# A change to a kernel

A Trainium2 kernel in raw Bass. Each change is traced through the code before it is run; then its result is given, and at the end why.

## The inputs

From the reference program:

~~~python
kernel_name = 'mk_seq_postln_d1_jaxref_r8_b17c87'
_drawn_inputs = setup_inputs
def setup_inputs(seed: int=0):
    np.random.seed(seed)
    _w = jnp.asarray
    def _L0_attn_setup():
        import jax, jax.numpy as jnp
        import numpy as np
        B, N, D = (8, 128, 512)
        H = 8
        HEAD_DIM = D // H
        E = HEAD_DIM // H
        key = jax.random.key(seed)
        ks = jax.random.split(key, 7)
        s = 0.02
        return {'x': jax.random.normal(ks[0], (B, N, D), dtype=jnp.float32), 'Wqk_w': jax.random.normal(ks[1], (2 * HEAD_DIM, D), dtype=jnp.float32) * s, 'Wqk_b': jnp.zeros((2 * HEAD_DIM,), dtype=jnp.float32), 'Wv_w': jax.random.normal(ks[2], (HEAD_DIM, D), dtype=jnp.float32) * s, 'Wv_b': jnp.zeros((HEAD_DIM,), dtype=jnp.float32), 'Wo_w': jax.random.normal(ks[3], (D, HEAD_DIM), dtype=jnp.float32) * s, 'Wo_b': jnp.zeros((D,), dtype=jnp.float32)}
    _L0_attn_in = _L0_attn_setup()
    def _L0_ffn_setup():
        import jax, jax.numpy as jnp
        import numpy as np
        H = 512
        I = 1792
        G = 128
        def dequant(q, s, g=G):
            O, In = q.shape
            return (q.reshape(O, In // g, g).astype(s.dtype) * s[:, :, None]).reshape(O, In)
        key = jax.random.key(seed)
        ks = jax.random.split(key, 7)
        x = jax.random.normal(ks[0], (2, 256, H), dtype=jnp.float32)
        def mk_qlinear(kq, ksc, out_d, in_d):
            q = jax.random.randint(kq, (out_d, in_d), -8, 8, dtype=jnp.int32)
            s = jax.random.uniform(ksc, (out_d, in_d // G), dtype=jnp.float32, minval=0.005, maxval=0.02)
            return (q, s)
        gate_q, gate_s = mk_qlinear(ks[1], ks[2], I, H)
        up_q, up_s = mk_qlinear(ks[3], ks[4], I, H)
        down_q, down_s = mk_qlinear(ks[5], ks[6], H, I)
        return {'x': x, 'gate_q': gate_q, 'gate_s': gate_s, 'up_q': up_q, 'up_s': up_s, 'down_q': down_q, 'down_s': down_s}
    _L0_ffn_in = _L0_ffn_setup()
    _d = {'L0_attn_x': _L0_attn_in['x'], 'L0_attn_Wqk_w': _L0_attn_in['Wqk_w'], 'L0_attn_Wqk_b': _L0_attn_in['Wqk_b'], 'L0_attn_Wv_w': _L0_attn_in['Wv_w'], 'L0_attn_Wv_b': _L0_attn_in['Wv_b'], 'L0_attn_Wo_w': _L0_attn_in['Wo_w'], 'L0_attn_Wo_b': _L0_attn_in['Wo_b'], 'L0_ffn_gate_q': _L0_ffn_in['gate_q'], 'L0_ffn_gate_s': _L0_ffn_in['gate_s'], 'L0_ffn_up_q': _L0_ffn_in['up_q'], 'L0_ffn_up_s': _L0_ffn_in['up_s'], 'L0_ffn_down_q': _L0_ffn_in['down_q'], 'L0_ffn_down_s': _L0_ffn_in['down_s']}
    _x0 = _d['L0_attn_x']
    _d['L0_attn_x'] = jax.random.normal(jax.random.fold_in(jax.random.key(seed), 1), (2, 1024, 512), dtype=_x0.dtype)
    del _x0
    return _d
def setup_inputs(seed=0):
    import zlib
    import numpy as np
    out = dict(_drawn_inputs(seed))
    spreads = {'L0_attn_Wqk_b': (0.0, 0.8), 'L0_attn_Wv_b': (0.0, 0.8), 'L0_attn_Wo_b': (0.0, 0.1)}
    factors = {'L0_attn_Wqk_w': 8.0, 'L0_attn_Wv_w': 8.0, 'L0_attn_Wo_w': 8.0}
    for name, (base, spread) in spreads.items():
        noise = np.random.default_rng([zlib.crc32(name.encode()), seed]).standard_normal(out[name].shape)
        drawn = base * np.exp(spread * noise) if base else spread * noise
        out[name] = jnp.asarray(drawn.astype(out[name].dtype))
    for name, factor in factors.items():
        out[name] = (out[name] * factor).astype(out[name].dtype)
    return out
~~~

## The kernel

This version passes the check below. Parts that the changes do not touch are left out, as marked.

~~~python
from contextlib import ExitStack
import numpy as np
import concourse.bass as bass
from concourse import mybir
ALU = mybir.AluOpType
ACT = mybir.ActivationFunctionType
F32 = mybir.dt.float32
F16 = mybir.dt.float16
I32 = mybir.dt.int32
AX = mybir.AxisListType
P = 128
B, N, D = 2, 1024, 512
T = B * N
H, E = 8, 8
HD = H * E
I = 1792
C = D // P
G = I // P
TB = 512
NB = T // TB
BT = TB // P
KT = N // P
KR = 96
TH = H // 2
ROWS = P // 2
MROW = 4 * E
PARTS = 4 * (1 + N // TB)
VC = 32
HG = 4
NG = H // HG
STEPS = NG * KT
ALL = NB * STEPS
FG = HG * BT * 2
FIRST = NB * NG * FG
AHEAD = FG + 8
TILES = NB * G
LAG = 3
NM = 6
HELD = 4
TINY = 2.0 ** -62
EPS = 1e-5
MINUS_ONES = float(np.array([0xBC00BC00], np.uint32).view(np.float32)[0])
def build(nc, x, xT, wqkT, bqk, wvT, bv, woT, gq, gs, uq, us, dq, ds, out):
    ctx = ExitStack()
    with ctx:
        def sb(name, shape, dt):
            return ctx.enter_context(nc.sbuf_tensor(name, shape, dt))
        def sem(name):
            return ctx.enter_context(nc.semaphore(name))
# ... lines 50 to 67 left out
        x1 = sb("x1", [P, T // P, D], F32)
# ... lines 69 to 92 left out
        still = sb("still", [P, TB], F16)
        avt = sb("avt", [P, 2, TB], F32)
        att = sb("att", [P, BT, KR], F32)
        attT = sb("attT", [KR, TB], F32)
        rec = sb("rec", [P, BT, HG], F32)
        mxh = sb("mxh", [P, 2, HG * BT, 2], F32)
        mx = sb("mx", [P, 2, HG * BT], F32)
        mres = sb("mres", [P, HG * BT], F32)
        mp = sb("mp", [P, 2, 3 * HG * BT], F16)
        mrows = sb("mrows", [3 * HG * BT, 2, P], F16)
# ... lines 103 to 107 left out
        ps = ctx.enter_context(nc.psum_tensor("ps", [P, 8, TB], F32))
        bank = [ps[:, k, :] for k in range(8)]
        AVB = 6
        VTB = (3, AVB)
        gbank, ubank = (bank[4], bank[7]), (bank[5], bank[6])
        RING = (4, 5, 7)
# ... lines 114 to 118 left out
        s_x = [sem(f"x_loaded{b}") for b in range(B)]
# ... lines 120 to 123 left out
        s_fill = sem("stack1_filled")
# ... lines 125 to 144 left out
        s_rf = sem("ring_full")
        s_rr = {"dve": sem("ring_read_by_dve"), "act": sem("ring_read_by_act")}
        s_mxc = sem("maxima_combined")
        s_msp = sem("maxima_split")
        s_mrow = sem("max_parts_ready")
        s_mld = [sem(f"max_rows_in_stack{g}") for g in range(NG)]
# ... lines 151 to 160 left out
        s_x1 = sem("x1_ready")
# ... lines 162 to 176 left out
        s_res = sem("result_ready")
        s_out = sem("output_stored")
        block = ctx.enter_context(nc.Block())
        def ring_at(n):
            first = [("first", AHEAD + 4 * n + j, 0) for j in range(4) if AHEAD + 4 * n + j < FIRST]
            other = []
            f, r = divmod(n + 2, KT)
            if r == 0 and f < NB * NG:
                other.append(("M", f, 0))
            f, r = divmod(n - 9, KT)
            if r == 0 and 0 <= f:
                other.append(("avT", f, 0))
            u, r = divmod(n - STEPS, STEPS)
            if 0 <= u < NB - 1:
                if r == 2:
                    other.append(("attT", u, 0))
                if r in WO_AT:
                    other.append(("wo", u, WO_AT.index(r)))
            return first + other
        WO_AT = (4, 7, 10, 13)
        before = [("first", n, 0) for n in range(AHEAD)]
        before.insert(FG + 2, ("M", 0, 0))
        tail = [("avT", NB * NG - 1, 0), ("attT", NB - 1, 0)] + [("wo", NB - 1, k) for k in range(BT)]
        ring_order = before + [use for n in range(ALL) for use in ring_at(n)]
        BEFORE_TAIL = len(ring_order)
        ring_order = ring_order + tail
        ring_index = {use: i for i, use in enumerate(ring_order)}
        def ring_bank(*use):
            i = ring_index[use]
            return bank[RING[i % 3] if i < BEFORE_TAIL else (i - BEFORE_TAIL) % C]
        def ring_count(*use):
            return ring_index[use] + 1
        def reader(use):
            return "act" if use[0] in ("attT", "wo") else "dve"
        read_counts = []
        for i, use in enumerate(ring_order):
            read_counts.append(1 + sum(reader(other) == reader(use) for other in ring_order[:i]))
        def wait_read(engine, *use):
            engine.wait_ge(s_rr[reader(use)], read_counts[ring_index[use]])
        def wait_ring_read(engine, end):
            for name in ("dve", "act"):
                engine.wait_ge(s_rr[name], sum(reader(use) == name for use in ring_order[:end]))
        placed = [use for t in range(TH) for use in ((1, 0, t), (0, 0, t), (1, 1, t))] + [(0, 1, t) for t in range(TH)]
        PUT = (0, 1, AVB)
        def half_slots(kind, part):
            return slice(part, part + 3, 2) if kind == 0 else slice(2 * part, 2 * part + 2)
        def place_rows(engine, jj):
            for kind in range(2):
                for part in range(2):
                    for slot in range(4)[half_slots(kind, part)]:
                        r, at = ROWS * jj + E * slot, kind * HD + jj * HD // 2
                        src = (high, low)[part][at:at + HD // 2, :]
                        if kind:
                            engine.dma_start(ks[1][r:r + E, :, :], src).then_inc(s_stk1[jj], 16)
                            continue
                        for k in range(N // TB):
                            engine.dma_start(qs[1][r:r + E, k, :, :], src[:, k * TB:(k + 1) * TB])\
                                .then_inc(s_stk1[jj], 16)
# ... lines 235 to 241 left out
        def slots_of_periods():
            slots, turns, t = {}, {}, 0
            ring = {0: [[tail[0]], [], [tail[1]], []], 1: [[use] for use in tail[2:6]]}
            for p in range(2 * TILES):
                slots[p] = [[("ring", *use) for use in uses] for uses in ring.get(p, [[]] * C)]
                if p < HELD or len(turns) == NB:
                    continue
                if t and t % G == 0 and t // G - 1 not in turns:
                    blk = t // G - 1
                    turns[blk] = p
                    slots[p] = [[], [("turn", blk, 0)], [("turn", blk, 1)], [("turn", blk, 2), ("turn", blk, 3)]]
                elif t < TILES and t + LAG <= p:
                    two = t + LAG < p and t % G < G - 1
                    downs = [("down", t + k, c) for k in range(1 + two) for c in range(C)]
                    slots[p] = [downs[k * (1 + two):(k + 1) * (1 + two)] for k in range(C)]
                    t += 1 + two
            return slots, turns
        slots, turns = slots_of_periods()
        PERIODS = max(p for p in slots if any(slots[p])) + 1
        def apply_by_dve(u):
            return u >= NB - 2
        def down_by_act(c):
            return c < C - 1
        @block.sync
        def _(sp):
            def load_xt(b):
                for k in range(2):
                    if b == 0 and k == 0:
                        sp.dma_start(wqk_s[:], wqkT).then_inc(s_wqk, 16)
                    for c in range(C):
                        q0 = (2 * b + k) * TB
                        sp.dma_start(xt[k][:, c, :], xT[c, :, q0:q0 + TB]).then_inc(s_xt[k][c], 16)
                    if b == 0 and k == 0:
                        sp.dma_start(bqk_s[:], bqk).then_inc(s_bqk, 16)
            load_xt(0)
            sp.dma_start(wv_s[:], wvT).then_inc(s_wv, 16)
            sp.dma_start(bv_s[:], bv).then_inc(s_wv, 16)
            sp.wait_ge(s_proj, 3)
            load_xt(1)
            sp.dma_start(wo_s[:], woT).then_inc(s_wo, 16)
            def max_rows(f):
                u, g = divmod(f, NG)
                sp.wait_ge(s_rr["dve"], read_counts[ring_index["M", f, 0]])
                sp.wait_ge(s_rf, ring_count("first", (f + 1) * FG - 1, 0))
                b, k = divmod(u, N // TB)
                for jj in range(2):
                    r = ROWS * jj + MROW
                    sp.dma_start(qs[b][r:r + 3, k, 2 * g:2 * g + 2, :],
                                 mrows[6 * BT * jj:6 * BT * (jj + 1), f % 2, :]).then_inc(s_mld[g], 16)
            max_rows(0)
            sp.dma_start(gs_s[:], gs).then_inc(s_sc, 16)
            sp.dma_start(us_s[:], us).then_inc(s_sc, 16)
            sp.dma_start(ds_s[:], ds).then_inc(s_sc, 16)
            sp.wait_ge(s_low, 3)
            sp.wait_ge(s_fill, 6)
            place_rows(sp, 1)
            max_rows(1)
            sp.dma_start(x1[:, 0:8, :], x[0:8].rearrange("t p n -> p t n")).then_inc(s_x[0], 16)
            max_rows(2)
            max_rows(3)
            for jj in range(2):
                sp.wait_ge(s_stk1[jj], 16 * PARTS)
            sp.wait_ge(s_vt, B)
            sp.dma_start(x1[:, 8:16, :], x[8:16].rearrange("t p n -> p t n")).then_inc(s_x[1], 16)
            def turn_x1(u):
                for t in range(BT):
                    sp.wait_ge(s_lo, BT * u + t + 1)
                    if u >= 2 and t == 0:
                        sp.wait_ge(s_av, (u - 1) * 2 * STEPS)
                    sp.dma_start_transpose(x1t[u][:, t, :, :], split[:, t, :, :].rearrange("p s d -> p (s d)"))\
                        .then_inc(s_x1t[u], 16)
            for f in range(4, NB * NG):
                max_rows(f)
                if f in (4, 6, 7):
                    turn_x1((4, 6, 7).index(f))
            turn_x1(NB - 1)
            for blk in range(NB - 1):
                sp.wait_ge(s_res, BT * (blk + 1))
                sp.dma_start(out[blk * BT:(blk + 1) * BT].rearrange("t p n -> p t n"),
                             x1[:, blk * BT:(blk + 1) * BT, :]).then_inc(s_out, 16)
            for t in range(T // P - BT, T // P):
                sp.wait_ge(s_res, t + 1)
                sp.dma_start(out[t], x1[:, t, :]).then_inc(s_out, 16)
            sp.wait_ge(s_out, 16 * (NB - 1 + BT))
        @block.gpsimd
        def _(pool):
            nc.gpsimd.memset(ident[:], 0.0).then_inc(s_id, 1)
            pool.wait_ge(s_id, 1)
            nc.gpsimd.affine_select(out=ident[:], in_=ident[:], compare_op=ALU.not_equal, fill=1.0, base=0,
                                    pattern=[[-1, P]], channel_multiplier=1).then_inc(s_id, 1)
            nc.gpsimd.memset(kbias[:], 0.0).then_inc(s_fill, 1)
            nc.gpsimd.memset(onerow[:], 1.0).then_inc(s_pick, 1)
            nc.gpsimd.memset(pick[:].bitcast(F32), 0.0).then_inc(s_pick, 1)
            pool.wait_ge(s_fill, 1)
# ... lines 336 to 347 left out
            for jj in range(2):
                r = ROWS * jj + MROW
                nc.gpsimd.memset(kbias[r:r + 3, :], -1.0).then_inc(s_fill, 1)
            pool.wait_ge(s_fill, 3)
            nc.gpsimd.memset(stack[1][:].bitcast(F32), 0.0).then_inc(s_fill, 1)
            pool.wait_ge(s_fill, 4)
            for jj in range(2):
                r = ROWS * jj + MROW
                nc.gpsimd.memset(stack[1][r:r + 3, TH * N:].bitcast(F32), MINUS_ONES).then_inc(s_fill, 1)
            def inverse(n, tiles=slice(0, BT)):
                pool.wait_ge(s_st, n + 1)
                nc.gpsimd.tensor_scalar(veps[:, tiles], mv[:, tiles, 1], EPS, None, ALU.add).then_inc(s_ve, 1)
                pool.wait_ge(s_ve, n + 1)
                nc.gpsimd.tensor_tensor(rstd[:, tiles], veps[:, tiles], mhalf[:, tiles], ALU.pow).then_inc(s_rstd, 1)
            for c in range(C):
                pool.wait_ge(s_xt[1][c], 32)
            for c in range(C):
                pool.dma_start(wg[:, c, :], gq[c]).then_inc(s_gu, 16)
                pool.dma_start(wu[:, c, :], uq[c]).then_inc(s_gu, 16)
            pool.wait_ge(s_high, 4)
            pool.wait_ge(s_fill, 6)
            pool.wait_ge(s_put, len(placed))
            nc.gpsimd.tensor_tensor(low, qkf, high, ALU.subtract).then_inc(s_low, 1)
            pool.wait_ge(s_low, 3)
            place_rows(pool, 0)
            for g in range(0, G, G // 2):
                pool.dma_start(wd[:, g:g + G // 2, :], dq[g:g + G // 2].rearrange("g p n -> p g n"))\
                    .then_inc(s_dq, 16)
            def x1_parts(u, t):
                n = BT * u + t
                pool.wait_ge(s_x1, n + 1)
                if u and t == 0:
                    pool.wait_ge(s_x1t[u - 1], 16 * BT)
                nc.gpsimd.tensor_copy(split[:, t, 0, :], x1[:, n, :]).then_inc(s_hi, 1)
                pool.wait_ge(s_hi, n + 1)
                nc.gpsimd.tensor_tensor(split[:, t, 1, :], x1[:, n, :], split[:, t, 0, :], ALU.subtract)\
                  .then_inc(s_lo, 1)
            def apply(n, done, tiles=range(BT)):
                pool.wait_ge(s_rstd, n + 1)
                for t in tiles:
                    x1_t = x1[:, (n % NB) * BT + t, :]
                    nc.gpsimd.tensor_scalar(x1_t, x1_t, mv[:, t, 0:1], rstd[:, t:t + 1], ALU.subtract, ALU.mult)\
                      .then_inc(done, 1)
            def add_attention(u, t):
                n = BT * u + t
                if t == 0:
                    pool.wait_ge(s_x[u * TB // N], 16)
                wait_read(pool, "wo", u, t)
                nc.gpsimd.tensor_tensor(x1[:, n, :], wob[:, t, :], x1[:, n, :], ALU.add).then_inc(s_add, 1)
            for u in range(NB - 1):
                for t in range(BT):
                    add_attention(u, t)
                inverse(u)
                if not apply_by_dve(u):
                    apply(u, s_x1)
                    for t in range(BT):
                        x1_parts(u, t)
            def inner_parts(t):
                pool.wait_ge(s_us[t % 2], C * (t // 2 + 1))
                if t >= NM:
                    pool.wait_ge(s_df[C - 1], t - NM + 1)
                nc.gpsimd.tensor_copy(mparts[:, 0, t % NM, :], sg[t % 2]).then_inc(s_mh, 1)
                pool.wait_ge(s_mh, t + 1)
                nc.gpsimd.tensor_tensor(mparts[:, 1, t % NM, :], sg[t % 2], mparts[:, 0, t % NM, :], ALU.subtract)\
                  .then_inc(s_ml, 1)
            for t in range(BT):
                add_attention(NB - 1, t)
            for p in range(PERIODS):
                if 2 <= p < TILES + 2:
                    inner_parts(p - 2)
                if 5 <= p < 5 + BT:
                    x1_parts(NB - 2, p - 5)
                if p == 10:
                    inverse(NB - 1)
                if 11 <= p < 11 + BT:
                    x1_parts(NB - 1, p - 11)
                for blk in range(NB - 1):
                    if p == turns[blk] + 3:
                        inverse(NB + blk)
                    if turns[blk] + 3 <= p < turns[blk] + 3 + BT:
                        apply(NB + blk, s_res, [p - turns[blk] - 3])
            for k in range(BT):
                inverse(2 * NB - 1 + k, slice(k, k + 1))
        @block.scalar
        def _(act):
            def project_qk(b):
                for k in range(2):
                    act.wait_ge(s_proj, 3 * b + k + 1)
                    if b and k == 0:
                        act.wait_ge(s_low, 2)
                    nc.scalar.activation(qkf[:, k * TB:(k + 1) * TB], bank[k], ACT.Identity, bias=bqk_s[:])\
                      .then_inc(s_projr, 1)
            def project_v(b):
                act.wait_ge(s_proj, 3 * b + 3)
                if b:
                    act.wait_ge(s_vt, b)
                else:
                    act.wait_ge(s_wv, 32)
                nc.scalar.activation(vtmp, bank[2], ACT.Identity, bias=bv_s[:]).then_inc(s_projr, 1)
            def high_parts(b):
                act.wait_ge(s_unit, 3 * b + 3)
                if b:
                    act.wait_ge(s_put, len(placed))
                for k in range(2):
                    cols = slice(k * TB, (k + 1) * TB)
                    if b:
                        nc.scalar.activation(qkf[:, cols], qkf[:, cols], ACT.Copy, scale=unit[:, b:b + 1])\
                          .then_inc(s_scaled, 1)
                        act.wait_ge(s_scaled, k + 1)
                        nc.scalar.activation(high[:, cols], qkf[:, cols], ACT.Copy).then_inc(s_high, 1)
                    else:
                        nc.scalar.activation(high[:, cols], qkf[:, cols], ACT.Copy, scale=unit[:, b:b + 1])\
                          .then_inc(s_high, 1)
            def keep(n):
                kind, k, t = placed[n]
                act.wait_ge(s_put, n + 1)
                if kind:
                    nc.scalar.activation(ks[0][:, t, k * TB:(k + 1) * TB], bank[PUT[n % 3]], ACT.Identity,
                                         bias=kbias[:]).then_inc(s_kept, 1)
                else:
                    nc.scalar.activation(qs[0][:, k, t, :], bank[PUT[n % 3]], ACT.Copy).then_inc(s_kept, 1)
            def exps(n):
                for pair in range(2):
# ... lines 471 to 476 left out
                                         scale=gamma[:, n // (ALL // B):n // (ALL // B) + 1]).then_inc(s_exp, 1)
            def av_out(f):
                act.wait_ge(s_av, (f + 1) * KT)
                if f >= 2:
                    act.wait_ge(s_rf, ring_count("avT", f - 2, 0))
                nc.scalar.activation(avt[:, f % 2, :], bank[AVB], ACT.Copy).then_inc(s_ave, 1)
            def wo_out(u, t):
                act.wait_ge(s_rf, ring_count("wo", u, t))
                if u:
                    act.wait_ge(s_add, BT * (u - 1) + t + 1)
                nc.scalar.activation(wob[:, t, :], ring_bank("wo", u, t), ACT.Copy).then_inc(s_rr["act"], 1)
            def att_out(u):
                act.wait_ge(s_rf, ring_count("attT", u, 0))
                nc.scalar.activation(attT[:], ring_bank("attT", u, 0)[0:KR, :], ACT.Copy).then_inc(s_rr["act"], 1)
            def ring_use(kind, u, k):
                if kind == "attT":
                    att_out(u)
                if kind == "wo":
                    wo_out(u, k)
            act.wait_ge(s_const, 1)
            nc.scalar.activation(warm[:], mhalf[:, 0:1], ACT.Identity)
            act.wait_ge(s_bqk, 16)
            project_qk(0)
            high_parts(0)
            act.wait_ge(s_fill, 3)
            for n in range(3):
                keep(n)
            project_v(0)
            for n in range(3, len(placed)):
                keep(n)
            project_qk(1)
            project_v(1)
            high_parts(1)
            for n in range(ALL):
                exps(n)
                if n and n % KT == 0:
                    av_out(n // KT - 1)
                for use in ring_at(n):
# ... lines 515 to 518 left out
            def scale_gate(t, c):
                act.wait_ge(s_gf[t % 2], C * (t // 2) + c + 1)
                nc.scalar.activation(gbank[t % 2], gbank[t % 2], ACT.Copy, scale=gr[:, t % G, c:c + 1])\
                  .then_inc(s_gs[t % 2], 1)
            def silu(t):
                act.wait_ge(s_gf[t % 2], C * (t // 2 + 1))
                if t >= 2:
                    act.wait_ge(s_ml, t - 1)
                nc.scalar.activation(sg[t % 2], gbank[t % 2], ACT.Silu, scale=gs_s[:, t % G, C - 1:C])\
                  .then_inc(s_gs[t % 2], 1)
# ... lines 529 to 538 left out
            def slot(p, k):
                for what, *args in slots[p][k]:
                    if what == "ring":
                        ring_use(*args)
                    if what == "down" and down_by_act(args[1]):
                        down_out(*args)
# ... lines 545 to 558 left out
        def _(pe):
            def projections(b):
                def qk(k, c):
                    pe.wait_ge(s_xt[k][c], 16 * (b + 1))
                    if b and c == 0:
                        pe.wait_ge(s_projr, 3 * b)
                        pe.wait_ge(s_kept, len(placed))
                    mm = nc.tensor.matmul(bank[k], wqk_s[:, c, :], xt[k][:, c, :], start=(c == 0), stop=(c == C - 1))
                    if c == C - 1:
                        mm.then_inc(s_proj, 1)
                def v(c):
                    for k in range(2):
                        mm = nc.tensor.matmul(bank[2][k * HD:(k + 1) * HD, :], wv_s[:, c, :], xt[k][:, c, :],
                                              start=(c == 0), stop=(c == C - 1))
                    if c == C - 1:
                        mm.then_inc(s_proj, 1)
                def vt():
                    pe.wait_ge(s_projr, 3 * (b + 1))
                    if b == 0:
                        pe.wait_ge(s_unit, 3)
                    for t in range(BT):
                        mm = nc.tensor.transpose(bank[VTB[b]][:, t * P:(t + 1) * P], vtmp[:, t * P:(t + 1) * P], ident[:])
                    mm.then_inc(s_vt, 1)
                def turn_tops():
                    pe.wait_ge(s_topc, b + 1)
                    if b:
                        pe.wait_ge(s_vc, 2 * b)
                    else:
                        pe.wait_ge(s_id, 2)
                    nc.tensor.transpose(bank[3][0:1, 0:P], tops[:, 2:3], ident[:]).then_inc(s_turned, 1)
                def cast_scales():
                    pe.wait_ge(s_row, 5 * (b + 1))
                    if b == 0:
                        pe.wait_ge(s_pick, 1)
                    nc.tensor.matmul(bank[3][:, P:P + 3], onerow[:], row[0:1, 4:7], start=True, stop=True)\
                      .then_inc(s_cast, 1)
                return [(qk, k, c) for k in range(2) for c in range(C)] + [(v, 0), (v, 1), (turn_tops,), (v, 2), (v, 3),
                                                                           (cast_scales,), (vt,)]
            def put(n):
                kind, k, t = placed[n]
                if n == 0:
                    pe.wait_ge(s_pick, 18)
                pe.wait_ge(s_high, k + 1)
                pe.wait_ge(s_low, k + 1)
                if n >= 3:
                    pe.wait_ge(s_kept, n - 2)
                for part in range(2):
                    mm = nc.tensor.matmul(bank[PUT[n % 3]], pick[:, kind, part, t, :],
                                          (high, low)[part][:, k * TB:(k + 1) * TB], start=(part == 0), stop=(part == 1))
                mm.then_inc(s_put, 1)
# ... lines 609 to 620 left out
            def ring_use(kind, u, k):
                i = ring_index[kind, u, k]
                if 3 <= i < BEFORE_TAIL:
                    wait_read(pe, *ring_order[i - 3])
                if (kind, u, k) == tail[0]:
                    pe.wait_ge(s_exp, 2 * ALL)
                if i >= BEFORE_TAIL + C:
                    wait_read(pe, *ring_order[i - C])
                dst = ring_bank(kind, u, k)
                if kind == "first":
                    first_pass(u)
                    return
                if kind == "M":
                    pe.wait_ge(s_mrow, u + 1)
                    mm = nc.tensor.transpose(dst[0:3 * HG * BT, :].bitcast(F16)[:, 0:P], mp[:, u % 2, :], ident16[:])
                elif kind == "avT":
                    pe.wait_ge(s_ave, u + 1)
                    for t in range(BT):
                        mm = nc.tensor.transpose(dst[:, t * P:(t + 1) * P], avt[:, u % 2, t * P:(t + 1) * P], ident[:])
                elif kind == "attT":
                    wait_read(pe, "avT", NG * u + 1, 0)
                    for t in range(BT):
                        mm = nc.tensor.transpose(dst[0:KR, t * P:(t + 1) * P], att[:, t, :], ident[:])
                else:
                    if k == 0:
                        pe.wait_ge(s_wo, 16)
                        wait_read(pe, "attT", u, 0)
                    mm = nc.tensor.matmul(dst, attT[:, k * P:(k + 1) * P], wo_s[:], start=True, stop=True)
                mm.then_inc(s_rf, 1)
# ... lines 650 to 668 left out
            def av(n):
# ... lines 670 to 681 left out
                mm.then_inc(s_av, 1)
            def piece(p):
                p[0](*p[1:])
            pe.wait_ge(s_still, 1)
# ... lines 686 to 688 left out
            pieces = projections(0)
            turn_v = pieces.pop()
            for n, p in enumerate(pieces):
                if n == 2 * C:
                    pe.wait_ge(s_wv, 32)
                piece(p)
            for n in range(2):
                put(n)
            later = [(put, n) for n in range(2, 6)] + [turn_v] + [(put, n) for n in range(6, len(placed))]
            later += projections(1)
            for n, use in enumerate(before):
                ring_use(*use)
                if n % 2:
                    for _ in range(2 if len(later) > 15 else 1):
                        piece(later.pop(0))
            for p in later:
                piece(p)
            for n in range(ALL):
                uses = ring_at(n)
                early = 2 if uses and uses[0][0] == "first" else 0
                scores(n, 0)
                for use in uses[0:early]:
                    ring_use(*use)
# ... lines 712 to 757 left out
            def slot(p, k):
                for what, *args in slots[p][k]:
                    if what == "ring":
                        ring_use(*args)
                    elif what == "down":
                        down(*args)
                    else:
                        turn(*args)
# ... lines 766 to 777 left out
        def _(dve):
# ... lines 779 to 786 left out
            def row_maxima(b):
                for k in range(2):
                    dve.wait_ge(s_projr, 3 * b + k + 1)
                    nc.vector.tensor_reduce(tops[:, k:k + 1], qkf[:, k * TB:(k + 1) * TB], AX.X, ALU.max,
                                            apply_absolute_value=True).then_inc(s_top, 1)
                dve.wait_ge(s_top, 2 * b + 2)
                nc.vector.tensor_tensor(tops[:, 2:3], tops[:, 0:1], tops[:, 1:2], ALU.max).then_inc(s_topc, 1)
            def scale_row(b):
                dve.wait_ge(s_turned, b + 1)
                src = bank[3][0:1, 0:P].rearrange("p (a n) -> p a n", a=2)
                nc.vector.tensor_reduce(row[:, 0:2], src, AX.X, ALU.max).then_inc(s_row, 1)
                dve.wait_ge(s_row, 5 * b + 1)
                nc.vector.tensor_scalar(row[:, 0:2], row[:, 0:2], 2.0 ** -100, 1.0 / 32, ALU.max, ALU.mult)\
                  .then_inc(s_row, 1)
                dve.wait_ge(s_row, 5 * b + 2)
                bits = row[:, :].bitcast(I32)
                nc.vector.tensor_scalar(bits[:, 2:4], bits[:, 0:2], 0x7F800000, None, ALU.bitwise_and).then_inc(s_row, 1)
                dve.wait_ge(s_row, 5 * b + 3)
                nc.vector.reciprocal(row[:, 4:6], row[:, 2:4]).then_inc(s_row, 1)
                nc.vector.tensor_tensor(row[:, 6:7], row[:, 2:3], row[:, 3:4], ALU.mult).then_inc(s_row, 1)
            def place_scales(b):
                dve.wait_ge(s_cast, b + 1)
                for kind in range(2):
                    own = slice(kind * HD, (kind + 1) * HD)
                    nc.vector.tensor_copy(unit[own, b:b + 1], bank[3][own, P + kind:P + kind + 1]).then_inc(s_unit, 1)
                nc.vector.tensor_copy(gamma[:, b:b + 1], bank[3][:, P + 2:P + 3]).then_inc(s_unit, 1)
# ... lines 813 to 819 left out
            def place_v(b):
                dve.wait_ge(s_vt, b + 1)
                for k in range(2):
                    src = bank[VTB[b]].rearrange("p (t k h e) -> p t k h e", t=BT, k=2, h=H)[:, :, k, :, :]
                    nc.vector.tensor_copy(vst[b][:, k * BT:(k + 1) * BT, :, 0:E], src).then_inc(s_vc, 1)
            def reduce(n):
                u, g, tt, qt, half, jj = first_unit(n)
                f, qh = NG * u + g, (2 * jj + tt) * BT + qt
                dve.wait_ge(s_rf, ring_count("first", n, 0))
                nc.vector.tensor_reduce(mxh[:, f % 2, qh, half:half + 1], ring_bank("first", n, 0), AX.X, ALU.max)\
                  .then_inc(s_rr["dve"], 1)
            def combine(f):
                wait_read(dve, "first", (f + 1) * FG - 1, 0)
                if f >= 2:
                    dve.wait_ge(s_rf, ring_count("M", f - 2, 0))
                nc.vector.tensor_tensor(mx[:, f % 2, :], mxh[:, f % 2, :, 0], mxh[:, f % 2, :, 1], ALU.max)\
                  .then_inc(s_mxc, 1)
                part = [mp[:, f % 2, :].rearrange("p (j i q) -> p i j q", j=2, i=3)[:, i, :, :] for i in range(3)]
                top = mx[:, f % 2, :].rearrange("p (j q) -> p j q", j=2)
                rest = mres[:].rearrange("p (j q) -> p j q", j=2)
                dve.wait_ge(s_mxc, f + 1)
                nc.vector.tensor_copy(part[0], top).then_inc(s_msp, 1)
                dve.wait_ge(s_msp, 3 * f + 1)
                nc.vector.tensor_tensor(rest, top, part[0], ALU.subtract).then_inc(s_msp, 1)
                dve.wait_ge(s_msp, 3 * f + 2)
                nc.vector.tensor_copy(part[1], rest).then_inc(s_msp, 1)
                dve.wait_ge(s_msp, 3 * f + 3)
                nc.vector.tensor_tensor(part[2], rest, part[1], ALU.subtract).then_inc(s_mrow, 1)
            def max_out(f):
                dve.wait_ge(s_rf, ring_count("M", f, 0))
                if f >= 2:
                    dve.wait_ge(s_mld[f % NG], 16 * 2 * (f // NG))
                nc.vector.tensor_copy(mrows[:, f % 2, :], ring_bank("M", f, 0)[0:3 * HG * BT, :].bitcast(F16)[:, 0:P])\
                  .then_inc(s_rr["dve"], 1)
            def normalise(f):
                dve.wait_ge(s_rf, ring_count("avT", f, 0))
                g = f % NG
                src = ring_bank("avT", f, 0).rearrange("p (t h v) -> p t h v", t=BT, h=HG)
                nc.vector.reciprocal(rec[:], src[:, :, :, E]).then_inc(s_rec, 1)
                dve.wait_ge(s_rec, f + 1)
                dst = att[:, :, g * HG * E:(g + 1) * HG * E].rearrange("p t (h e) -> p t h e", h=HG)
                nc.vector.tensor_tensor(dst, src[:, :, :, 0:E], rec[:].unsqueeze(3).to_broadcast([P, BT, HG, E]),
                                        ALU.mult).then_inc(s_rr["dve"], 1)
            def attention_stats(u, t):
                dve.wait_ge(s_add, BT * u + t + 1)
                nc.vector.bn_stats(st[:, t, :], x1[:, u * BT + t, :]).then_inc(s_bn, 1)
            def mean_variance(n):
                dve.wait_ge(s_bn, BT * (n + 1))
                if n > NB:
                    dve.wait_ge(s_res, BT * (n - NB))
                elif n:
                    dve.wait_ge(s_x1, BT * n)
                for t in range(BT):
                    op = nc.vector.bn_aggr(mv[:, t, :], st[:, t, :])
                op.then_inc(s_st, 1)
            def apply(u, tiles=range(BT)):
                dve.wait_ge(s_rstd, u + 1)
                for t in tiles:
                    x1_t = x1[:, u * BT + t, :]
                    nc.vector.tensor_scalar(x1_t, x1_t, mv[:, t, 0:1], rstd[:, t:t + 1], ALU.subtract, ALU.mult)\
                      .then_inc(s_x1, 1)
            def scale_ratios():
                dve.wait_ge(s_sc, 48)
                nc.vector.tensor_tensor(small[:], scales[:], scales[:], ALU.mult).then_inc(s_raw, 1)
                dve.wait_ge(s_raw, 1)
                nc.vector.tensor_scalar(small[:], small[:], TINY * TINY / 4, TINY, ALU.is_lt, ALU.mult).then_inc(s_raw, 1)
                dve.wait_ge(s_raw, 2)
                nc.vector.tensor_tensor(scales[:], small[:], scales[:], ALU.add).then_inc(s_raw, 1)
                dve.wait_ge(s_raw, 3)
                nc.vector.reciprocal(small[:], scales[:]).then_inc(s_raw, 1)
                dve.wait_ge(s_raw, 4)
                for first, last, n in ((0, 2 * G * C, C), (2 * G * C, 3 * G * C, G)):
                    own, after, to = [tile[:, first:last].rearrange("p (a n) -> p a n", n=n)
                                      for tile in (scales, small, ratio)]
                    nc.vector.tensor_tensor(to[:, :, 0:n - 1], own[:, :, 0:n - 1], after[:, :, 1:n], ALU.mult)\
                      .then_inc(s_ratio, 1)
# ... lines 896 to 898 left out
            low_parts()
            def ring_use(kind, u, k):
                if kind == "first":
                    reduce(u)
                    if (u + 1) % FG == 0:
                        combine(u // FG)
                elif kind == "M":
                    max_out(u)
                elif kind == "avT":
                    normalise(u)
            for n, use in enumerate(before):
                ring_use(*use)
                if n == 7:
                    place_v(0)
                if n == 32:
                    row_maxima(1)
                if n == AHEAD - 2:
                    scale_row(1)
            place_scales(1)
            for n in range(ALL):
                for use in ring_at(n):
                    ring_use(*use)
                if n == 0:
                    place_v(1)
                if n > STEPS and n % STEPS >= 14:
                    for k in range(2):
                        attention_stats(n // STEPS - 1, 2 * (n % STEPS - 14) + k)
                if n > STEPS and n % STEPS == 15:
                    mean_variance(n // STEPS - 1)
                if n == STEPS:
                    scale_ratios()
            def scale_up(t, c):
                dve.wait_ge(s_uf[t % 2], C * (t // 2) + c + 1)
                if t == 0 and c == 0:
                    dve.wait_ge(s_ratio, 2)
                nc.vector.tensor_scalar(ubank[t % 2], ubank[t % 2], ur[:, t % G, c:c + 1], None, ALU.mult)\
                  .then_inc(s_us[t % 2], 1)
            def product(t):
                dve.wait_ge(s_uf[t % 2], C * (t // 2 + 1))
                dve.wait_ge(s_gs[t % 2], C * (t // 2 + 1))
                nc.vector.scalar_tensor_tensor(out=sg[t % 2], in0=ubank[t % 2], scalar=us_s[:, t % G, C - 1:C],
                                               in1=sg[t % 2], op0=ALU.mult, op1=ALU.mult).then_inc(s_us[t % 2], 1)
# ... lines 941 to 950 left out
            def add_result(blk, k):
                n = BT * blk + k
                dve.wait_ge(s_tf, n + 1)
                nc.vector.tensor_tensor(x1[:, n, :], bank[k], x1[:, n, :], ALU.add).then_inc(s_tr, 1)
            def result_stats(blk, k):
                n = BT * blk + k
                dve.wait_ge(s_tr, n + 1)
                nc.vector.bn_stats(st[:, k, :], x1[:, n, :]).then_inc(s_bn, 1)
            def slot(p, k):
                for what, *args in slots[p][k]:
                    if what == "ring":
                        ring_use(*args)
                    elif what == "down" and not down_by_act(args[1]):
                        down_out(*args)
                    elif what == "turn" and args[0] < NB - 1:
                        add_result(*args)
            for p in range(PERIODS):
                slot(p, 0)
                if p < TILES:
                    scale_up(p, 0)
                if 1 <= p <= TILES:
                    scale_up(p - 1, 2)
                slot(p, 1)
                if p in (3, 4):
                    for k in range(2):
                        attention_stats(NB - 1, 2 * (p - 3) + k)
                if 5 <= p < 5 + BT:
                    apply(NB - 2, [p - 5])
                if p == 9:
                    mean_variance(NB - 1)
                if 11 <= p < 11 + BT:
                    apply(NB - 1, [p - 11])
                for blk in range(NB - 1):
                    if p in (turns[blk] + 1, turns[blk] + 2):
                        for k in range(2):
                            result_stats(blk, 2 * (p - turns[blk] - 1) + k)
                    if p == turns[blk] + 2:
                        mean_variance(NB + blk)
# ... lines 989 to 1006 left out
def kernel(L0_attn_x, L0_attn_Wqk_w, L0_attn_Wqk_b, L0_attn_Wv_w, L0_attn_Wv_b, L0_attn_Wo_w, L0_attn_Wo_b,
# ... lines 1008 to 1015 left out
    wo = np.zeros((KR, D), np.float32)
    wo[0:HD] = np.asarray(L0_attn_Wo_w).T
    wo[HD] = np.asarray(L0_attn_Wo_b)
# ... lines 1019 to 1035 left out
    args = [nc.dram_tensor(name, a.shape, mybir.dt.from_np(a.dtype), kind="ExternalInput").ap()
            for name, a in arrays.items()]
    out = nc.dram_tensor("out", (T // P, P, D), F32, kind="ExternalOutput").ap()
# ... lines 1039 to 1042 left out
~~~

## The check

Each version is built for the chip and then run in the instruction-level simulator with its race detector on. The run must end, and the outputs must be finite and agree with the reference within bounds. A version can fail by a data race, a semaphore race, a deadlock, NaN or inf, wrong values, a read of memory that it has not written, or a refusal by the build. The simulator fills memory that was never written with NaN and refuses most reads of bytes that still belong to an earlier tile.

## Change 1, to the kernel above

~~~diff
--- before.py
+++ after.py
@@ -32,7 +32,7 @@
 ALL = NB * STEPS
 FG = HG * BT * 2
 FIRST = NB * NG * FG
-AHEAD = FG + 8
+AHEAD = FG + 12
 TILES = NB * G
 LAG = 3
 NM = 6
@@ -180,7 +180,7 @@
         def ring_at(n):
             first = [("first", AHEAD + 4 * n + j, 0) for j in range(4) if AHEAD + 4 * n + j < FIRST]
             other = []
-            f, r = divmod(n + 2, KT)
+            f, r = divmod(n + 3, KT)
             if r == 0 and f < NB * NG:
                 other.append(("M", f, 0))
             f, r = divmod(n - 9, KT)
@@ -193,9 +193,9 @@
                 if r in WO_AT:
                     other.append(("wo", u, WO_AT.index(r)))
             return first + other
-        WO_AT = (4, 7, 10, 13)
+        WO_AT = (4, 6, 7, 8)
         before = [("first", n, 0) for n in range(AHEAD)]
-        before.insert(FG + 2, ("M", 0, 0))
+        before.insert(FG + 4, ("M", 0, 0))
         tail = [("avT", NB * NG - 1, 0), ("attT", NB - 1, 0)] + [("wo", NB - 1, k) for k in range(BT)]
         ring_order = before + [use for n in range(ALL) for use in ring_at(n)]
         BEFORE_TAIL = len(ring_order)
@@ -207,7 +207,7 @@
         def ring_count(*use):
             return ring_index[use] + 1
         def reader(use):
-            return "act" if use[0] in ("attT", "wo") else "dve"
+            return "act" if use[0] in ("attT", "wo", "M") else "dve"
         read_counts = []
         for i, use in enumerate(ring_order):
             read_counts.append(1 + sum(reader(other) == reader(use) for other in ring_order[:i]))
@@ -259,7 +259,7 @@
         slots, turns = slots_of_periods()
         PERIODS = max(p for p in slots if any(slots[p])) + 1
         def apply_by_dve(u):
-            return u >= NB - 2
+            return u >= 1
         def down_by_act(c):
             return c < C - 1
         @block.sync
@@ -281,7 +281,7 @@
             sp.dma_start(wo_s[:], woT).then_inc(s_wo, 16)
             def max_rows(f):
                 u, g = divmod(f, NG)
-                sp.wait_ge(s_rr["dve"], read_counts[ring_index["M", f, 0]])
+                sp.wait_ge(s_rr["act"], read_counts[ring_index["M", f, 0]])
                 sp.wait_ge(s_rf, ring_count("first", (f + 1) * FG - 1, 0))
                 b, k = divmod(u, N // TB)
                 for jj in range(2):
@@ -292,11 +292,11 @@
             sp.dma_start(gs_s[:], gs).then_inc(s_sc, 16)
             sp.dma_start(us_s[:], us).then_inc(s_sc, 16)
             sp.dma_start(ds_s[:], ds).then_inc(s_sc, 16)
+            sp.dma_start(x1[:, 0:8, :], x[0:8].rearrange("t p n -> p t n")).then_inc(s_x[0], 16)
             sp.wait_ge(s_low, 3)
             sp.wait_ge(s_fill, 6)
             place_rows(sp, 1)
             max_rows(1)
-            sp.dma_start(x1[:, 0:8, :], x[0:8].rearrange("t p n -> p t n")).then_inc(s_x[0], 16)
             max_rows(2)
             max_rows(3)
             for jj in range(2):
@@ -312,9 +312,10 @@
                         .then_inc(s_x1t[u], 16)
             for f in range(4, NB * NG):
                 max_rows(f)
-                if f in (4, 6, 7):
-                    turn_x1((4, 6, 7).index(f))
-            turn_x1(NB - 1)
+                if f == 5:
+                    turn_x1(0)
+            for u in range(1, NB):
+                turn_x1(u)
             for blk in range(NB - 1):
                 sp.wait_ge(s_res, BT * (blk + 1))
                 sp.dma_start(out[blk * BT:(blk + 1) * BT].rearrange("t p n -> p t n"),
@@ -364,8 +365,21 @@
             for c in range(C):
                 pool.dma_start(wg[:, c, :], gq[c]).then_inc(s_gu, 16)
                 pool.dma_start(wu[:, c, :], uq[c]).then_inc(s_gu, 16)
+            def split_max(f):
+                part = [mp[:, f % 2, :].rearrange("p (j i q) -> p i j q", j=2, i=3)[:, i, :, :] for i in range(3)]
+                top = mx[:, f % 2, :].rearrange("p (j q) -> p j q", j=2)
+                rest = mres[:].rearrange("p (j q) -> p j q", j=2)
+                pool.wait_ge(s_mxc, f + 1)
+                nc.gpsimd.tensor_copy(part[0], top).then_inc(s_msp, 1)
+                pool.wait_ge(s_msp, 3 * f + 1)
+                nc.gpsimd.tensor_tensor(rest, top, part[0], ALU.subtract).then_inc(s_msp, 1)
+                pool.wait_ge(s_msp, 3 * f + 2)
+                nc.gpsimd.tensor_copy(part[1], rest).then_inc(s_msp, 1)
+                pool.wait_ge(s_msp, 3 * f + 3)
+                nc.gpsimd.tensor_tensor(part[2], rest, part[1], ALU.subtract).then_inc(s_mrow, 1)
+            pool.wait_ge(s_fill, 6)
+            split_max(0)
             pool.wait_ge(s_high, 4)
-            pool.wait_ge(s_fill, 6)
             pool.wait_ge(s_put, len(placed))
             nc.gpsimd.tensor_tensor(low, qkf, high, ALU.subtract).then_inc(s_low, 1)
             pool.wait_ge(s_low, 3)
@@ -394,14 +408,17 @@
                     pool.wait_ge(s_x[u * TB // N], 16)
                 wait_read(pool, "wo", u, t)
                 nc.gpsimd.tensor_tensor(x1[:, n, :], wob[:, t, :], x1[:, n, :], ALU.add).then_inc(s_add, 1)
-            for u in range(NB - 1):
-                for t in range(BT):
-                    add_attention(u, t)
-                inverse(u)
-                if not apply_by_dve(u):
-                    apply(u, s_x1)
+            for f in range(1, NB * NG):
+                split_max(f)
+                u, odd = divmod(f - 3, 2)
+                if f >= 3 and odd == 0:
                     for t in range(BT):
-                        x1_parts(u, t)
+                        add_attention(u, t)
+                if f == 4:
+                    inverse(0)
+                    apply(0, s_x1)
+                    for t in range(BT):
+                        x1_parts(0, t)
             def inner_parts(t):
                 pool.wait_ge(s_us[t % 2], C * (t // 2 + 1))
                 if t >= NM:
@@ -415,12 +432,11 @@
             for p in range(PERIODS):
                 if 2 <= p < TILES + 2:
                     inner_parts(p - 2)
-                if 5 <= p < 5 + BT:
-                    x1_parts(NB - 2, p - 5)
-                if p == 10:
-                    inverse(NB - 1)
-                if 11 <= p < 11 + BT:
-                    x1_parts(NB - 1, p - 11)
+                for u in range(1, NB):
+                    if p == 6 * u - 4:
+                        inverse(u)
+                    if 6 * u - 3 <= p < 6 * u - 3 + BT:
+                        x1_parts(u, p - 6 * u + 3)
                 for blk in range(NB - 1):
                     if p == turns[blk] + 3:
                         inverse(NB + blk)
@@ -480,6 +496,12 @@
                 if f >= 2:
                     act.wait_ge(s_rf, ring_count("avT", f - 2, 0))
                 nc.scalar.activation(avt[:, f % 2, :], bank[AVB], ACT.Copy).then_inc(s_ave, 1)
+            def max_out(f):
+                act.wait_ge(s_rf, ring_count("M", f, 0))
+                if f >= 2:
+                    act.wait_ge(s_mld[f % NG], 16 * 2 * (f // NG))
+                nc.scalar.activation(mrows[:, f % 2, :], ring_bank("M", f, 0)[0:3 * HG * BT, :].bitcast(F16)[:, 0:P],
+                                     ACT.Copy).then_inc(s_rr["act"], 1)
             def wo_out(u, t):
                 act.wait_ge(s_rf, ring_count("wo", u, t))
                 if u:
@@ -493,6 +515,8 @@
                     att_out(u)
                 if kind == "wo":
                     wo_out(u, k)
+                if kind == "M":
+                    max_out(u)
             act.wait_ge(s_const, 1)
             nc.scalar.activation(warm[:], mhalf[:, 0:1], ACT.Identity)
             act.wait_ge(s_bqk, 16)
@@ -692,17 +716,15 @@
                 if n == 2 * C:
                     pe.wait_ge(s_wv, 32)
                 piece(p)
-            for n in range(2):
+            for n in range(3):
                 put(n)
-            later = [(put, n) for n in range(2, 6)] + [turn_v] + [(put, n) for n in range(6, len(placed))]
+            later = [(put, n) for n in range(3, 6)] + [turn_v] + [(put, n) for n in range(6, len(placed))]
+            closely = len(later)
             later += projections(1)
             for n, use in enumerate(before):
                 ring_use(*use)
-                if n % 2:
-                    for _ in range(2 if len(later) > 15 else 1):
-                        piece(later.pop(0))
-            for p in later:
-                piece(p)
+                if later and (n < closely or n % 2):
+                    piece(later.pop(0))
             for n in range(ALL):
                 uses = ring_at(n)
                 early = 2 if uses and uses[0][0] == "first" else 0
@@ -834,23 +856,6 @@
                     dve.wait_ge(s_rf, ring_count("M", f - 2, 0))
                 nc.vector.tensor_tensor(mx[:, f % 2, :], mxh[:, f % 2, :, 0], mxh[:, f % 2, :, 1], ALU.max)\
                   .then_inc(s_mxc, 1)
-                part = [mp[:, f % 2, :].rearrange("p (j i q) -> p i j q", j=2, i=3)[:, i, :, :] for i in range(3)]
-                top = mx[:, f % 2, :].rearrange("p (j q) -> p j q", j=2)
-                rest = mres[:].rearrange("p (j q) -> p j q", j=2)
-                dve.wait_ge(s_mxc, f + 1)
-                nc.vector.tensor_copy(part[0], top).then_inc(s_msp, 1)
-                dve.wait_ge(s_msp, 3 * f + 1)
-                nc.vector.tensor_tensor(rest, top, part[0], ALU.subtract).then_inc(s_msp, 1)
-                dve.wait_ge(s_msp, 3 * f + 2)
-                nc.vector.tensor_copy(part[1], rest).then_inc(s_msp, 1)
-                dve.wait_ge(s_msp, 3 * f + 3)
-                nc.vector.tensor_tensor(part[2], rest, part[1], ALU.subtract).then_inc(s_mrow, 1)
-            def max_out(f):
-                dve.wait_ge(s_rf, ring_count("M", f, 0))
-                if f >= 2:
-                    dve.wait_ge(s_mld[f % NG], 16 * 2 * (f // NG))
-                nc.vector.tensor_copy(mrows[:, f % 2, :], ring_bank("M", f, 0)[0:3 * HG * BT, :].bitcast(F16)[:, 0:P])\
-                  .then_inc(s_rr["dve"], 1)
             def normalise(f):
                 dve.wait_ge(s_rf, ring_count("avT", f, 0))
                 g = f % NG
@@ -902,8 +907,6 @@
                     reduce(u)
                     if (u + 1) % FG == 0:
                         combine(u // FG)
-                elif kind == "M":
-                    max_out(u)
                 elif kind == "avT":
                     normalise(u)
             for n, use in enumerate(before):
@@ -912,19 +915,20 @@
                     place_v(0)
                 if n == 32:
                     row_maxima(1)
-                if n == AHEAD - 2:
+                if n == 38:
                     scale_row(1)
-            place_scales(1)
+                if n == 43:
+                    place_scales(1)
             for n in range(ALL):
                 for use in ring_at(n):
                     ring_use(*use)
                 if n == 0:
                     place_v(1)
-                if n > STEPS and n % STEPS >= 14:
+                if n in (STEPS + 9, STEPS + 10):
                     for k in range(2):
-                        attention_stats(n // STEPS - 1, 2 * (n % STEPS - 14) + k)
-                if n > STEPS and n % STEPS == 15:
-                    mean_variance(n // STEPS - 1)
+                        attention_stats(0, 2 * (n - STEPS - 9) + k)
+                if n == STEPS + 10:
+                    mean_variance(0)
                 if n == STEPS:
                     scale_ratios()
             def scale_up(t, c):
@@ -971,15 +975,14 @@
                 if 1 <= p <= TILES:
                     scale_up(p - 1, 2)
                 slot(p, 1)
-                if p in (3, 4):
-                    for k in range(2):
-                        attention_stats(NB - 1, 2 * (p - 3) + k)
-                if 5 <= p < 5 + BT:
-                    apply(NB - 2, [p - 5])
-                if p == 9:
-                    mean_variance(NB - 1)
-                if 11 <= p < 11 + BT:
-                    apply(NB - 1, [p - 11])
+                for u in range(1, NB):
+                    if p in (6 * u - 6, 6 * u - 5):
+                        for k in range(2):
+                            attention_stats(u, 2 * (p - 6 * u + 6) + k)
+                    if p == 6 * u - 5:
+                        mean_variance(u)
+                    if 6 * u - 3 <= p < 6 * u - 3 + BT:
+                        apply(u, [p - 6 * u + 3])
                 for blk in range(NB - 1):
                     if p in (turns[blk] + 1, turns[blk] + 2):
                         for k in range(2):
~~~

### Trace

**Step 1. The diff, hunk by hunk.**
- `AHEAD` goes 40 to 44 (FG = 32), so `before` holds 44 "first" uses plus M 0.
- `ring_at`: M f moves to `n + 3 = 8f`.
- `WO_AT` becomes (4, 6, 7, 8), and M 0 is inserted at index FG + 4 = 36.
- `reader`: "M" now belongs to "act", which touches `s_rr`, `read_counts`, `wait_read`.
- `apply_by_dve(u)` becomes `u >= 1`.
- sync: `max_rows` waits on `s_rr["act"]`; the first x1 load moves up; the `turn_x1` calls move.
- gpsimd: `split_max` is added (mx, mp, mres, s_msp, s_mrow); the add, inverse and parts loops are reordered.
- scalar: `max_out` is added, with an "M" arm in `ring_use` (mrows, PSUM ring banks).
- tensor: three puts come first, and `later` is drained differently.
- vector: the split and `max_out` are removed; scale, stats and apply places move.

**Step 2. Ring numbers.** `before` indices 0..35 are first 0..35, index 36 is M 0, and 37..44 are first 36..43. `ring_at(0)` then begins with first 44. The last firsts come at n = 52 (44 + 208 + 3 = 255). M 1 comes at n = 5 and M 7 at n = 53. At n = 8f - 3 the firsts reach 44 + 4n + 3 = 32f + 35, past the 32f + 31 that `combine(f)` needs. The order of producer and M is sound.

**Step 3. PE `later` list.** `placed` has 12 + 4 = 16 entries. `later` starts as 3 puts, `turn_v` and 10 puts, so `closely` = 14; `projections(1)` adds 8 + 7 = 15, giving 29. The loop pops at n = 0..13 (14 pieces) and at odd n = 15..43 (15 pieces). All 29 are issued, so dropping the trailing `for p in later` loses nothing.

**Step 4. Do the moved vector calls meet their pieces?** Piece 14 + j is issued at n = 15 + 2j. The last qk of `projections(1)` is j = 7, n = 29; `row_maxima(1)` is at 32. `turn_tops` is j = 10, n = 35; `scale_row(1)` is at 38. `cast_scales` is j = 13, n = 41; `place_scales(1)` is at 43. None of these closes a cycle by itself.

**Step 5. Put 2 ahead of the ring.** It writes `bank[AVB]` = bank 6, which is not in RING (4, 5, 7). Put 3 waits `s_kept >= 1`, and put 5 waits for 3. The scalar engine does `keep(0..2)` before `project_v(0)`, so `turn_v`, which needs `s_projr >= 3`, follows put 5 without a cycle. Put 6 needs `s_kept >= 4`, and `keep(3)` comes after `project_v(0)`. This closes.

**Step 6. `split_max(0)` on gpsimd.** Operands mx, mp and mres are SBUF, so the engine may use them; the Trainium skill forbids it only PSUM ("PSUM — Partial Sum Buffer"). `s_mxc >= 1` comes from `combine(0)` after first 31. The intermediate results are chained by `s_msp` 1, 2, 3. `s_fill >= 6` comes from its own memsets: 1 + 2 + 1 + 2. The earlier waits on `s_xt[1][c] >= 32` need `load_xt(1)`, released by `s_proj >= 3`. So `s_mrow` reaches 1 and PE can issue M 0 at index 36, whose wait on index 33 is a vector read.

**Step 7. Who reads M 0?** The question is which instruction performs the read that `reader` now assigns to act. The new code is `if kind == "M": max_out(u)` inside the scalar engine's `ring_use`. That helper is called from `for n in range(ALL): exps(n) ... for use in ring_at(n):`, and later from `slot`. M 0 is not in any `ring_at(n)`: f = 0 would need n = -3. It exists only through `before.insert(FG + 4, ("M", 0, 0))`.
On the vector engine M 0 was served by `for n, use in enumerate(before): ring_use(*use)`, and that arm is deleted. The printed scalar sequence goes `project_qk(1)`, `project_v(1)`, `high_parts(1)`, then directly `for n in range(ALL): exps(n)`. It has no pass over `before` and no `max_out(0)`. The left-out body after `for use in ring_at(n):` is unchanged, and `max_out` did not exist on this engine before. The read of M 0 has no issuer.

**Step 8. Follow the counts.** For M 0, `read_counts[36]` = 1 + 0 = 1 on act. PE runs index 37 (waits 34, vector) and 38 (waits 35, vector). At index 39, first 38, it executes `wait_read(pe, *ring_order[i - 3])`, which is `s_rr["act"] >= 1`.
Can another act increment fill the count? The printed incrementers are `max_out`, `wo_out` and `att_out`. The earliest call is `max_out(1)` at n = 5, and it first waits `s_rf >= ring_count("M", 1, 0)`, a position well past 39. PE increments `s_rf` one ring use at a time and is stopped with it at 39. `attT` and `wo` wait on still later positions. No surplus increment arrives, so the wait cannot end.

**Step 9. The other engines.** SP stops in `max_rows(0)` on `s_rr["act"] >= 1`, so mrows block 0 is never sent into the stack. The vector engine finishes index 38, then waits in `reduce` for an `s_rf` of 40. The scalar engine cannot get through its main loop: whatever `exps` waits for (left out), `max_out(1)` at n = 5 stops it. Gpsimd stops at `split_max(1)`, as `combine(1)` needs first 63.

**Step 10. Remaining places.** The x1 load moved up writes x1, which no printed line touches before `s_x[0]`; its aliases are not printed. `max_out` as an activation Copy reads fp16 out of PSUM into SBUF; the Trainium skill ("PSUM — Partial Sum Buffer") allows ScalarE reads of any dtype. For f = 1..7, `split_max(f)` with adds at f = 3, 5, 7 covers u = 0, 1, 2, and `add_attention(NB - 1, t)` follows. `mean_variance(0)` at n = 26 waits for four `s_bn`, after the adds that follow `split_max(3)`. The adds and `mean_variance(0)` are far past index 39, and no fault shows in any of these places.

**Step 11. Weighing.** No earlier race shows in the prologue: banks 0, 1, 6, 3 and the ring banks keep their waits. The missing scalar read of M 0 is certain on every schedule, and it stops PE at ring index 39, before the first score. The forecast is a hang.

Verdict before the run: it deadlocks (chance of passing: 3 in 100).

### Result

The version deadlocked.

~~~text
DeadlockException: Deadlock detected!
simulate(): machine quiescent with 49 timeline(s) still parked — deadlock:
  core 0 I-2386: parked on SemWait { wait: SyncWait { sync_type: semaphore, id: 142, ant_name: Some("ring_read_by_act"), wait_mode: sem_ge_imm, wait_value: Some(1), wait_reg: None }, receive_overhead_ns: 29 }
  core 0 I-238: parked on SemWait { wait: SyncWait { sync_type: semaphore, id: 134, ant_name: Some("qk_high_ready"), wait_mode: sem_ge_imm, wait_value: Some(4), wait_reg: None }, receive_overhead_ns: 8 }
  core 0 I-5991: parked on SemWait { wait: SyncWait { sync_type: semaphore, id: 140, ant_name: Some("ring_full"), wait_mode: sem_ge_imm, wait_value: Some(40), wait_reg: None }, receive_overhead_ns: 7 }
~~~

## Trying a fix

Step 7 found it: `ring_read_by_act` >= 1 is M 0's missing read, and `ring_full` >= 40 is the vector wait behind it. The `qk_high_ready` >= 4 wait shows `high_parts(1)` unfinished, and `max_out(0)` must stand after `project_qk(1)`, before `project_v(1)`.

~~~diff
--- before.py
+++ after.py
@@ -530,4 +530,5 @@
                 keep(n)
             project_qk(1)
+            max_out(0)
             project_v(1)
             high_parts(1)
~~~

`turn_tops` after index 35 needs `project_qk(1)`, which now precedes the read. The piece that brings `s_proj` to 6 follows index 39, which the read releases, so `project_v(1)` and then `high_parts(1)` can follow. `split_max(0)` waits for neither. M 0 is the first act read, so every count agrees. The left-out scalar dispatch and possible aliases of the earlier x1 load remain a modest risk. Chance of passing: 88 in 100.

The patched version passed the check.

The passing run confirms the added read and its place. The patched version was not run on a chip. The patch cures the fault: `max_out(0)` issues the missing read of M 0 and its increment, gives up no part of the change and adds no wait elsewhere. No other use in `before` belongs to act, so no other place needs mending. The moved x1 load and the other hunks were not tested alone.

## Why change 1 failed

The rule comes from the code: a wait ends only if some engine issues the increment that it counts, and not from behind another wait that depends on it. Before the change M 0 belonged to the vector engine, whose loop over `before` called `max_out(0)` in ring order. The scalar engine has no such loop. A chip would hang too, since the waits are in the program; not run there.

The trace in hindsight. The forecast was right, with the real cause. Step 7 found that M 0 has no reader, and Step 8 followed it to PE's stop before index 39.

Step 9 is false in two places. "`max_out(1)` at n = 5 stops it": the scalar engine never enters that loop, but stops in `project_v(1)` at `s_proj >= 6` with 5 reached, since `(v, 3)` belongs to n = 39. "Gpsimd stops at `split_max(1)`": Pool stops earlier, at `pool.wait_ge(s_high, 4)`. The counts in Steps 2 to 6 hold.

The patched version's pass leaves no checker failure behind Step 10's remaining places, among them the fp16 read and the moved load.

To carry over. When a change hands one kind of ring use to another engine, check that the new engine serves every use of that kind, those in the prologue list included. The added call must stand ahead of any wait whose producer cannot run before that read, and behind the work on its own engine that the use itself needs, as `project_qk(1)` is here.
